# A change to a kernel

A Trainium2 kernel in Tile for eight cores. Each change is traced through the code before it is run; then its result is given, and at the end why.

## The inputs

From the reference program:

~~~python
kernel_name = 'mk_conv_preact_d1_conv_nchw8_9882b9'
_drawn_inputs = setup_float32
def setup_float32(seed: int = 0):
    np.random.seed(seed)
    _w = jnp.asarray
    def _rec_inputs():
        import jax
        import jax.numpy as jnp
        _gk = jax.random.key(0)
        x = -0.000125 + 0.9999 * jax.random.normal(jax.random.fold_in(_gk, 1), (32, 8, 256, 512), jnp.float32)
        return x
    x = _rec_inputs()
    def _L0_conv_setup():
        import jax, jax.numpy as jnp
        import numpy as np
        T, B, N, D = (32, 8, 256, 512)
        TAU = 2.0
        VTH = 1.0
        ALPHA = 4.0
        def _spike(v):
            s = jax.nn.sigmoid(ALPHA * v)
            return s + jax.lax.stop_gradient((v > 0).astype(v.dtype) - s)
        key = jax.random.key(0)
        k0, k1, k2 = jax.random.split(key, 3)
        scale = 1.0 / np.sqrt(D)
        return {'x': jax.random.normal(k0, (T, B, N, D), jnp.float32), 'tr_mx': jnp.zeros((B, N, D), jnp.float32), 'W_lif': jax.random.normal(k1, (D, D), jnp.float32) * scale, 'b_lif': jnp.zeros((D,), jnp.float32), 'W_rec': jax.random.normal(k2, (D, D), jnp.float32) * scale, 'b_rec': jnp.zeros((D,), jnp.float32)}
    _L0_conv_all = _L0_conv_setup()
    _L0_conv_in = {k: v for k, v in _L0_conv_all.items() if k in ('tr_mx', 'W_lif', 'b_lif', 'W_rec', 'b_rec', )}
    del _L0_conv_all
    return {
        "x": x,
        "L0_conv_tr_mx": _L0_conv_in["tr_mx"],
        "L0_conv_W_lif": _L0_conv_in["W_lif"],
        "L0_conv_b_lif": _L0_conv_in["b_lif"],
        "L0_conv_W_rec": _L0_conv_in["W_rec"],
        "L0_conv_b_rec": _L0_conv_in["b_rec"],
    }
def setup_float32(seed=0):
    import zlib
    import numpy as np
    out = dict(_drawn_inputs(seed))
    spreads = {'L0_conv_tr_mx': (0.0, 0.587), 'L0_conv_b_lif': (0.0, 0.1), 'L0_conv_b_rec': (0.0, 0.1)}
    factors = {}
    for name, (base, spread) in spreads.items():
        noise = np.random.default_rng([zlib.crc32(name.encode()), seed]).standard_normal(out[name].shape)
        drawn = base * np.exp(spread * noise) if base else spread * noise
        out[name] = jnp.asarray(drawn.astype(out[name].dtype))
    for name, factor in factors.items():
        out[name] = (out[name] * factor).astype(out[name].dtype)
    return out
def setup_inputs():
    return {k: jnp.asarray(v).astype(jnp.bfloat16) for k, v in setup_float32(0).items()}
~~~

## The kernel

This version passes the check below.

~~~python
import ml_dtypes
import numpy as np
from concourse import bass, mybir
from concourse.libnrt import (
    PhysicalAddress,
    get_dma_mask_from_physical,
    logical_to_physical_core_id,
)
A = mybir.AluOpType
AF = mybir.ActivationFunctionType
ET = mybir.EngineType
BF = mybir.dt.bfloat16
F32 = mybir.dt.float32
T, B, N, D = 32, 8, 256, 512
NARM = 256
RING = 5
EARLY = 12
CHUNK = 2
BATCHES = [1, 1] + [2] * 15
LOCAL = 6
POW = 2
OUTSTANDING = 2
LEAD = 7
XT = 18
def input_shard_spec():
    return {
        "x": (None, ("core_a", "core_b"), None, None),
        "L0_conv_tr_mx": (("core_a", "core_b", "hbm"), None, None),
    }
def _consts():
    c = np.zeros((128, 40), np.float32)
    c[:, 0:32] = 2.0 ** np.arange(32)[None, :]
    c[:, 32] = 1.0
    c[65, 33] = -1.0
    return c
def _constb():
    c = np.zeros((128, 384), np.float32)
    c[:, 0:128] = np.eye(128)
    c[:, [128 + 64, 128 + 65, 128 + 96]] = -1.0
    c[:, [256 + 0, 256 + 32]] = 1.0
    return c.astype(ml_dtypes.bfloat16)
def _sel():
    s = np.zeros((8, 8, 128), np.float32)
    for r in range(8):
        s[r, 2 * (r // 2) : 2 * (r // 2) + 2, :] = 1.0 / (2 * N * D)
    return s.reshape(64, 128)
def kernel(tc, ins, outs):
    nc = tc.nc
    x, out = ins["x"], outs[0]
    consts = nc.inline_tensor(_consts(), name="gn_consts")
    constb = nc.inline_tensor(_constb(), name="gn_constb")
    seld = nc.inline_tensor(_sel(), name="gn_sel")
    batch_of, starts = {}, []
    t0 = 0
    for j, n in enumerate(BATCHES):
        starts.append(t0)
        for t in range(t0, t0 + n):
            batch_of[t] = j
        t0 += n
    with (
        tc.tile_pool(name="const", bufs=1) as cp,
        tc.tile_pool(name="work", bufs=2) as wp,
        tc.tile_pool(name="pst", bufs=1, space=bass.MemoryType.PSUM) as pst,
        tc.tile_pool(name="ps1", bufs=2, space=bass.MemoryType.PSUM) as ps1,
        tc.tile_pool(name="ps2", bufs=2, space=bass.MemoryType.PSUM) as ps2,
        tc.tile_pool(name="pss", bufs=1, space=bass.MemoryType.PSUM) as pss,
    ):
        ring = [cp.tile([128, 8, 2 * D], BF, name=f"ring{i}") for i in range(RING)]
        recvs = {j: cp.tile([8, 2 * n], F32, name=f"recv{j}") for j, n in enumerate(BATCHES) if starts[j] >= LOCAL}
        xs, xo = {}, {}
        cst = cp.tile([128, 40], F32, name="cst")
        onesn = cp.tile([128, 128], F32, name="onesn")
        half = cp.tile([128, 32], F32, name="half")
        cbf = cp.tile([128, 384], BF, name="cbf")
        sel = cp.tile([8, 128], F32, name="sel")
        wlh = [cp.tile([128, 2, D], BF, name=f"wl{k}") for k in range(2)]
        wl = [wlh[k // 2][:, k % 2, :] for k in range(4)]
        ones1 = cp.tile([128, 1], BF, name="ones1")
        both0 = cp.tile([128, 2, 2 * D], BF, name="both0")
        wr = cp.tile([128, 4, D], BF, name="wr")
        bl = cp.tile([1, D], BF, name="bl")
        br = cp.tile([128, 2, D], BF, name="br")
        lst = cp.tile([128, D], BF, name="lst")
        warm = wp.tile([128, 512], BF, name="warm", tag="ja", bufs=1)
        ident = cbf[:, 0:128]
        mem = cp.tile([128, 2 * D], BF, name="mem", tag="xx", bufs=XT)
        for t in range(T):
            if t < EARLY:
                xs[t] = cp.tile([128, 2 * D], BF, name=f"x{t}", tag="xx", bufs=XT)
            else:
                xs[t] = cp.tile([128, 2 * D], BF, name=f"x{t}")
        chunks = [list(range(t, min(T, t + CHUNK))) for t in range(EARLY, T, CHUNK)]
        def load_x(t):
            src = x[t, bass.ds(own, 1)].rearrange("o (p q) d -> p (o q d)", q=2)
            nc.sync.dma_start(out=xs[t][:], in_=src)
        def load_other(t):
            src = x[t, bass.ds(1 - own, 1)].rearrange("o (p q) d -> p (o q d)", q=2)
            xo[t] = wp.tile([128, 2 * D], BF, name=f"xo{t}", tag="xo", bufs=4)
            nc.sync.dma_start(out=xo[t][:], in_=src)
        with (
            tc.collective(
                replica_groups=[list(range(8))],
                shared_outs=[r[:] for r in ring] + [r[:] for r in recvs.values()] + [xs[t][:] for t in range(EARLY, T)],
                sems=len(recvs) + 2 * RING + 2 + len(chunks),
            ) as cc,
            tc.manual_schedule(),
        ):
            sems = list(cc.sems)
            st_sems = {j: sems.pop() for j in recvs}
            arr_sems = [sems.pop() for _ in range(RING)]
            credits = [sems.pop() for _ in range(RING)]
            fed = [sems.pop() for _ in chunks]
            told = sems.pop()
            arr_half = sems.pop()
            parts = {}
            negm, rstd, rs2, R = {}, {}, {}, {}
            def part(j, o=""):
                if (j, o) not in parts:
                    parts[j, o] = cp.tile([128, 2 * BATCHES[j]], F32, name=f"part{o}{j}")
                return parts[j, o]
            def add_up(t, src, o="", on_dve=False):
                j = batch_of[t]
                i = t - starts[j]
                p = part(j, o)[:, i : i + 1]
                if on_dve:
                    jd = wp.tile([128, 2 * D], BF, name="jd", bufs=1)
                    nc.vector.tensor_scalar(jd[:], src[:], 1.0, 0.0, op0=A.mult, op1=A.add, accum_out=p)
                else:
                    ja = wp.tile([128, 2 * D], BF, name="ja", bufs=1)
                    nc.scalar.activation(ja[:], src[:], AF.Identity, accum_out=p)
            def sum_other(t):
                j = batch_of[t]
                i = t - starts[j]
                sums = pss.tile([128, 1], F32, name="sums", tag="st")
                for c in range(8):
                    nc.tensor.matmul(
                        sums[:], xo[t][:, c * 128 : (c + 1) * 128], ones1[:], start=(c == 0), stop=(c == 7)
                    )
                nc.vector.tensor_copy(part(j, "o")[:, i : i + 1], sums[:])
            def square_up(t, src, o=""):
                j = batch_of[t]
                n, i = BATCHES[j], t - starts[j]
                ja = wp.tile([128, 2 * D], BF, name="ja", bufs=1)
                nc.scalar.activation(ja[:], src[:], AF.Square, accum_out=part(j, o)[:, n + i : n + i + 1])
            def stats_send(j):
                n = BATCHES[j]
                loc = pss.tile([1, 2 * n], F32, name="loc", tag="st")
                nc.tensor.matmul(loc[:], cst[:, 32:33], part(j)[:], start=True, stop=True)
                mine = cp.tile([1, 2 * n], F32, name=f"mine{j}")
                nc.scalar.copy(mine[:], loc[:])
                inc = cc.remote_dma_broadcast_einops(
                    recvs[j][:], mine[:], remote_sem=st_sems[j], repeat="R p f -> S (R p) f"
                )
                cc.wait_inc(st_sems[j], inc, acquire=[recvs[j][:]])
            def stats_finish(j):
                n, s0 = BATCHES[j], starts[j]
                tot = pss.tile([128, 2 * n], F32, name="tot", tag="st")
                if s0 < LOCAL:
                    nc.tensor.matmul(tot[:], onesn[:], part(j)[:], start=True, stop=False)
                    nc.tensor.matmul(tot[:], onesn[:], part(j, "o")[:], start=False, stop=True)
                else:
                    nc.tensor.matmul(tot[:], sel[:], recvs[j][:], start=True, stop=True)
                ms = cp.tile([128, 2 * n], F32, name=f"ms{j}")
                m, e2 = ms[:, 0:n], ms[:, n : 2 * n]
                nm = cp.tile([128, n], F32, name=f"nm{j}")
                ve = cp.tile([128, n], F32, name=f"ve{j}")
                rd = cp.tile([128, n], F32, name=f"rd{j}")
                r2 = cp.tile([128, n], F32, name=f"r2{j}")
                sd = cp.tile([128, n], F32, name=f"sd{j}")
                rr = cp.tile([128, n], BF, name=f"rr{j}")
                for i in range(n):
                    t = s0 + i
                    negm[t] = nm[:, i : i + 1]
                    rstd[t] = rd[:, i : i + 1]
                    rs2[t] = r2[:, i : i + 1]
                    R[t] = rr[:, i : i + 1]
                nc.vector.tensor_copy(ms[:], tot[:])
                yield
                nc.vector.scalar_tensor_tensor(ve[:], m, -1.0, m, op0=A.mult, op1=A.mult)
                nc.vector.tensor_scalar(nm[:], m, -1.0, None, op0=A.mult)
                yield
                nc.vector.tensor_tensor(ve[:], ve[:], e2, op=A.add)
                nc.vector.tensor_copy(rr[64:128, :], ms[64:128, 0:n])
                yield
                nc.vector.tensor_scalar(ve[:], ve[:], 0.0, 1e-5, op0=A.max, op1=A.add)
                nc.vector.tensor_tensor(rr[96:128, :], ms[96:128, 0:n], rr[96:128, :], op=A.subtract)
                if s0 < POW:
                    nc.gpsimd.tensor_tensor(rd[:], ve[:], half[:, 0:n], op=A.pow)
                    yield
                    nc.vector.tensor_tensor(rr[0:64, :], ve[0:64, :], rd[0:64, :], op=A.mult)
                    nc.vector.tensor_tensor(sd[:], ve[:], rd[:], op=A.mult)
                    nc.vector.tensor_tensor(r2[:], rd[:], cst[:, s0 : s0 + n], op=A.mult)
                else:
                    nc.scalar.activation(sd[:], ve[:], AF.Sqrt)
                    yield
                    nc.vector.tensor_copy(rr[0:64, :], sd[0:64, :])
                    nc.vector.reciprocal(rd[:], sd[:])
                    yield
                    nc.vector.tensor_tensor(r2[:], rd[:], cst[:, s0 : s0 + n], op=A.mult)
                nc.vector.tensor_tensor(rr[32:64, :], sd[32:64, :], rr[32:64, :], op=A.subtract)
            pending = []
            def small(k=1):
                for _ in range(k):
                    while pending:
                        try:
                            next(pending[0])
                            break
                        except StopIteration:
                            pending.pop(0)
            half_a, half_b = range(2), range(2, 4)
            xT, xm, p1, g = {}, {}, {}, {}
            state = {}
            def transposed(block):
                pt = pst.tile([128, 4, 256], BF, name="pt")
                for k in range(4):
                    for q in range(2):
                        a = q * D + k * 128
                        nc.tensor.transpose(pt[:, k, q * 128 : (q + 1) * 128], block(slice(a, a + 128)), ident)
                return pt
            def first(t):
                if t == 0:
                    pt = transposed(lambda c: both0[:, bass.ds(own_pe, 1), c].rearrange("p o f -> p (o f)"))
                else:
                    pt = transposed(lambda c: xs[t][:, c])
                xT[t] = cp.tile([128, 4, 256], BF, name=f"xT{t}", tag="xx", bufs=XT)
                i = t - starts[batch_of[t]]
                total = part(batch_of[t])[:, i : i + 1]
                if t == 0:
                    nc.vector.tensor_copy(xT[t][:], pt[:])
                elif t == 1:
                    nc.vector.tensor_scalar(xT[t][:], pt[:], 1.0, 0.0, op0=A.mult, op1=A.add, accum_out=total)
                else:
                    nc.scalar.activation(xT[t][:], pt[:], AF.Identity, accum_out=total)
            def center(t):
                xm[t] = wp.tile([128, 4, 256], BF, name="xm")
                if t == 0:
                    nc.gpsimd.tensor_scalar(xm[t][:], xT[t][:], negm[t], None, op0=A.add)
                    return
                nc.scalar.activation(xm[t][:], xT[t][:], AF.Identity, bias=negm[t])
            def shifted(t):
                src = xs[t][:]
                if t == 0:
                    src = both0[:, bass.ds(own_pool, 1), :].rearrange("p o f -> p (o f)")
                nc.gpsimd.tensor_tensor(xs[t][:], src, br[:].rearrange("p q d -> p (q d)"), op=A.add)
            def product_raw(t, part=range(4)):
                if t not in p1:
                    p1[t] = ps1.tile([128, 4, 256], F32, name="p1")
                for e in part:
                    for k in range(4):
                        nc.tensor.matmul(
                            p1[t][:, e, :],
                            wl[k][:, e * 128 : (e + 1) * 128],
                            xT[t][:, k, :],
                            start=(k == 0 and e % 2 == 0),
                            stop=False,
                        )
            def product_bias(t):
                for e in range(4):
                    nc.tensor.matmul(
                        p1[t][:, e, :],
                        lst[:, e * 128 : (e + 1) * 128],
                        R[t].broadcast_to([128, 256]),
                        start=False,
                        stop=(e % 2 == 1),
                    )
            def charge(t):
                Y = wp.tile([128, 4, 256], F32, name="Y", bufs=1)
                nc.vector.scalar_tensor_tensor(Y[:], p1[t][:], rs2[t], state["u"][:], op0=A.mult, op1=A.add)
                state["Y"] = Y
            def gate(t):
                g[t] = wp.tile([128, 4, 256], BF, name="g")
                nc.vector.scalar_tensor_tensor(
                    g[t][:], state["Y"][:], float(2.0 ** (t + 1)), xm[t][:], op0=A.is_le, op1=A.mult
                )
            def reset(t):
                u = wp.tile([128, 4, 256], F32, name="u", bufs=1)
                nc.vector.scalar_tensor_tensor(
                    u[:], state["Y"][:], float(2.0 ** (t + 1)), state["Y"][:], op0=A.is_le, op1=A.mult
                )
                state["u"] = u
            p2s = {}
            def second(t, halves=range(2)):
                for q in halves:
                    p2 = ps2.tile([128, D], F32, name="p2")
                    for k in range(4):
                        nc.tensor.matmul(
                            p2[:], g[t][:, k, q * 128 : (q + 1) * 128], wr[:, k, :], start=(k == 0), stop=(k == 3)
                        )
                    p2s[t, q] = p2
            def final(t, q):
                nc.vector.scalar_tensor_tensor(
                    ring[t % RING][:, 0, q * D : (q + 1) * D],
                    p2s.pop((t, q))[:],
                    rstd[t],
                    xs[t][:, q * D : (q + 1) * D],
                    op0=A.mult,
                    op1=A.add,
                )
            def phys(lg, r, par):
                return PhysicalAddress.from_phys(logical_to_physical_core_id(lg - lg % 8 + r, par, trn_type="TRN2"))
            def engines_for(me, peers):
                masks = {i: get_dma_mask_from_physical(me.phys, peers[i].phys) for i in range(1, 8)}
                engs = {}
                for i in sorted(masks, key=lambda i: bin(masks[i]).count("1")):
                    engs[i] = next(e for e in range(16) if masks[i] >> e & 1 and e not in engs.values())
                return engs
            feeds = {c + 4: c for c in range(len(chunks))}
            def ship(t, half=None):
                s, nxt = t % RING, (t + 1) % RING
                slot = ring[s][:] if half is None else ring[s][:, :, half * D : (half + 1) * D]
                arrived = arr_half if half == 0 else arr_sems[s]
                for arm in tc.SwitchCoreId([ET.Pool], n=NARM):
                    lg, par = arm.logical, arm.node_id_4 & 1
                    r = lg % 8
                    peers = [phys(lg, i, par) for i in range(8)]
                    c = feeds.get(t)
                    if c is not None and r == 1:
                        mask = get_dma_mask_from_physical(arm.pa.phys, peers[0].phys)
                        for i in chunks[c]:
                            cc.remote_dma(
                                xs[i][:],
                                xo[i][:],
                                remote_sem=fed[c],
                                pid=peers[0].pnc,
                                routing_id=peers[0].rid,
                                dma_engine_mask=mask,
                            )
                    if c is not None and r == 0:
                        mask = get_dma_mask_from_physical(peers[1].phys, arm.pa.phys)
                        cc.wait_inc(
                            fed[c], len(chunks[c]) * bin(mask).count("1"), acquire=[xs[i][:] for i in chunks[c]]
                        )
                    if r != 0:
                        mask = get_dma_mask_from_physical(arm.pa.phys, peers[0].phys)
                        if t >= RING:
                            cc.wait_inc(credits[s], 1, block_collective=True)
                        cc.remote_dma(
                            slot[:, r, :],
                            slot[:, 0, :],
                            remote_sem=arrived,
                            pid=peers[0].pnc,
                            routing_id=peers[0].rid,
                            dma_engine_mask=mask,
                        )
                    else:
                        if half == 0:
                            cc.wait_entry_barrier(synchronizes=[ring[s][:]])
                        if RING <= t + 1 < T:
                            engs = engines_for(arm.pa, peers)
                            cc.remote_sem_update(
                                credits[nxt],
                                pid=peers[1].pnc,
                                routing_id=peers[1].rid,
                                dma_engine_mask=1 << engs[1],
                                release=[ring[nxt][:]],
                                local_sem=told,
                            )
                            cc.remote_dma_fused(
                                [
                                    bass.RemoteDMATransfer(
                                        dma_engine_mask=1 << engs[i],
                                        srcs=[],
                                        dsts=[
                                            bass.Dst(None, rid=peers[i].rid, pnc=peers[i].pnc, write_sem=credits[nxt].sem)
                                        ],
                                        alu_op=bass.HOSTGEN_ALU_COPY,
                                    )
                                    for i in range(2, 8)
                                ],
                                local_sem=told,
                            )
                        if t == T - 1:
                            cc.wait_inc(told, 7 * (T - RING), block_collective=True)
                        tot = sum(bin(get_dma_mask_from_physical(p.phys, peers[0].phys)).count("1") for p in peers[1:])
                        cc.wait_inc(arrived, tot, acquire=[slot])
            pieces = []
            def store(t, half=None):
                slot = ring[t % RING][:]
                dst = out[t].rearrange("b (p q) d -> p b (q d)", q=2)
                with tc.If(pid == 0):
                    for i in range(2 if half is None else 1):
                        if half is None:
                            part = (slice(None), slice(4 * i, 4 * i + 4), slice(None))
                        else:
                            part = (slice(None), slice(None), slice(half * D, half * D + D))
                        if len(pieces) >= OUTSTANDING:
                            nc.sync.keepalive_nop([nc.sync.lower_ap(pieces[-OUTSTANDING])])
                        nc.sync.dma_start(out=dst[part], in_=slot[part])
                        pieces.append(dst[part])
            wld = ins["L0_conv_W_lif"][:, :].rearrange("(h k p) e -> h p k e", p=128, k=2)
            nc.scalar.dma_start(out=cbf[:], in_=constb[:, :])
            for i in range(2):
                nc.sync.dma_start(out=both0[:, i, :], in_=x[0, i].rearrange("(p q) d -> p (q d)", q=2))
            for k in range(2):
                nc.scalar.dma_start(out=wlh[k][:], in_=wld[k])
            nc.sync.dma_start(out=mem[:], in_=ins["L0_conv_tr_mx"][0].rearrange("(p q) d -> p (q d)", q=2))
            nc.gpsimd.dma_start(out=cst[:], in_=consts[:, :])
            nc.gpsimd.dma_start(out=bl[:], in_=ins["L0_conv_b_lif"][:].rearrange("(o d) -> o d", o=1))
            pid = nc.sync.partition_id()
            own = pid % 2
            own_pe = nc.tensor.partition_id() % 2
            own_pool = nc.gpsimd.partition_id() % 2
            nc.vector.memset(warm[:], 0.0)
            nc.vector.memset(onesn[:], 1.0 / (2 * N * D))
            nc.vector.memset(half[:], -0.5)
            nc.vector.memset(ones1[:], 1.0)
            wact = cp.tile([128, 8], F32, name="wact")
            nc.vector.memset(wact[:], 0.0)
            nc.scalar.activation(wact[:], wact[:], AF.Sqrt)
            load_x(1)
            load_other(1)
            nc.sync.dma_start(out=wr[:], in_=ins["L0_conv_W_rec"][:, :].rearrange("(k p) e -> p k e", p=128))
            nc.sync.dma_start(
                out=br[:],
                in_=ins["L0_conv_b_rec"][:].rearrange("(o q d) -> o q d", o=1, q=1).broadcast_to([128, 2, D]),
            )
            load_x(2)
            load_other(2)
            load_x(3)
            load_other(3)
            nc.sync.dma_start(out=sel[:], in_=seld[bass.ds(pid * 8, 8), :])
            load_x(4)
            load_other(4)
            for t in range(5, EARLY):
                load_x(t)
            wps = ps2.tile([128, D], F32, name="p2")
            for i in range(5):
                nc.tensor.matmul(wps[:], warm[:, 0:128], warm[:], start=True, stop=True)
            add_up(0, both0[:, 0, :], "", True)
            square_up(0, both0[:, 0, :])
            add_up(0, both0[:, 1, :], "o", True)
            first(0)
            square_up(0, both0[:, 1, :], "o")
            rows = ps2.tile([128, D], F32, name="p2")
            nc.tensor.matmul(rows[:], cbf[0:1, 256:384], bl[:], start=True, stop=False)
            fin = stats_finish(0)
            for k in range(4):
                nc.tensor.matmul(rows[:], cbf[:, 128:256], wl[k], start=False, stop=(k == 3))
                if k == 1:
                    for _ in range(4):
                        next(fin)
            rowh = wp.tile([128, D], BF, name="rowh", tag="jd", bufs=1)
            nc.scalar.copy(rowh[:], rows[:])
            nc.vector.scalar_tensor_tensor(lst[:], rowh[:], cst[:, 33:34], rows[:], op0=A.mult, op1=A.add)
            for _ in fin:
                pass
            center(0)
            product_raw(0, half_a)
            memt = transposed(lambda c: mem[:, c])
            u0 = wp.tile([128, 4, 256], F32, name="u", bufs=1)
            nc.scalar.activation(u0[:], memt[:], AF.Copy)
            state["u"] = u0
            product_raw(0, half_b)
            product_bias(0)
            square_up(1, xs[1])
            square_up(1, xo[1], "o")
            def paced(t):
                if t < 3 or t - 3 >= len(chunks):
                    return
                c = chunks[t - 3]
                nc.sync.keepalive_nop([nc.sync.lower_ap(xm[t][:])])
                with tc.If(pid != 0):
                    for i in c:
                        load_x(i)
                for i in c:
                    xo[i] = wp.tile([128, 2 * D], BF, name=f"xo{i}", tag="xo", bufs=4)
                with tc.If(pid == 1):
                    for i in c:
                        nc.sync.dma_start(out=xo[i][:], in_=x[i, 0].rearrange("(p q) d -> p (q d)", q=2))
            def ship_out(t, half=None):
                ship(t, half)
                store(t, half)
            def finish(t):
                pending.append(stats_finish(batch_of[t]))
                small()
            def square_own(*ts):
                for t in ts:
                    if t < T:
                        square_up(t, xs[t])
            def square_other(t):
                square_up(t, xo[t], "o")
            def take(*ts):
                for t in ts:
                    if t < T:
                        first(t)
            def tell(t):
                if t < T and t >= LOCAL and (t == T - 1 or batch_of[t + 1] != batch_of[t]):
                    stats_send(batch_of[t])
            add_up(1, xo[1], "o", True)
            charge(0)
            first(1)
            gate(0)
            finish(1)
            shifted(0)
            product_raw(1, half_a)
            second(0, [0])
            small(3)
            square_up(2, xs[2])
            square_up(2, xo[2], "o")
            reset(0)
            center(1)
            final(0, 0)
            ship_out(0, 0)
            small(9)
            product_raw(1, half_b)
            product_bias(1)
            take(2)
            second(0, [1])
            sum_other(2)
            shifted(1)
            square_own(3)
            square_other(3)
            charge(1)
            gate(1)
            final(0, 1)
            ship_out(0, 1)
            take(3)
            product_raw(2, half_a)
            sum_other(3)
            finish(2)
            second(1, [0])
            small(3)
            shifted(2)
            square_own(4)
            center(2)
            take(4)
            product_raw(2, half_b)
            reset(1)
            small(9)
            product_bias(2)
            final(1, 0)
            second(1, [1])
            square_other(4)
            load_other(5)
            charge(2)
            final(1, 1)
            ship_out(1)
            sum_other(4)
            product_raw(3)
            product_bias(3)
            shifted(3)
            square_own(5)
            take(5)
            square_other(5)
            gate(2)
            sum_other(5)
            second(2)
            reset(2)
            center(3)
            final(2, 0)
            finish(4)
            shifted(4)
            take(6)
            square_own(6)
            charge(3)
            small(1)
            final(2, 1)
            ship_out(2)
            paced(3)
            product_raw(4)
            take(7)
            gate(3)
            small(2)
            square_own(7)
            center(4)
            second(3, [0])
            tell(7)
            reset(3)
            small(9)
            product_bias(4)
            second(3, [1])
            final(3, 0)
            shifted(5)
            take(8)
            square_own(8)
            charge(4)
            final(3, 1)
            ship_out(3)
            paced(4)
            product_raw(5)
            product_bias(5)
            take(9)
            square_own(9)
            gate(4)
            second(4)
            tell(9)
            center(5)
            reset(4)
            final(4, 0)
            shifted(6)
            take(10)
            square_own(10)
            charge(5)
            final(4, 1)
            ship_out(4)
            paced(5)
            finish(6)
            product_raw(6)
            take(11)
            small(2)
            gate(5)
            small()
            second(5)
            center(6)
            square_own(11)
            reset(5)
            take(12)
            square_own(12)
            tell(11)
            small(9)
            product_bias(6)
            final(5, 0)
            shifted(7)
            for t in range(6, T):
                if t + 2 < T and starts[batch_of[t + 2]] == t + 2:
                    pending.append(stats_finish(batch_of[t + 2]))
                    steps = (1, 1, 2)
                else:
                    steps = (1, 9, 0)
                charge(t)
                small(steps[0])
                final(t - 1, 1)
                small(steps[1])
                ship_out(t - 1)
                paced(t)
                if t + 1 < T:
                    product_raw(t + 1)
                    product_bias(t + 1)
                if t + 2 < T:
                    shifted(t + 2)
                take(t + LEAD)
                square_own(t + LEAD)
                gate(t)
                second(t)
                if t + 1 < T:
                    center(t + 1)
                tell(t + LEAD)
                small(steps[2])
                reset(t)
                final(t, 0)
            final(T - 1, 1)
            ship_out(T - 1)
~~~

## The check

Each version is built for the chip and then run in the instruction-level simulator with its race detector on. The run must end, and the outputs must be finite and agree with the reference within bounds. A version can fail by a data race, a semaphore race, a deadlock, NaN or inf, wrong values, a read of memory that it has not written, or a refusal by the build. The simulator fills memory that was never written with NaN and refuses most reads of bytes that still belong to an earlier tile. Tile gives a tile its slot at its first write; tiles of one tag take their slots in the order in which the code first writes them, while other ready work may be reordered; a deadlock over slots is found when the kernel is built.

## Change 1, to the kernel above

~~~diff
--- before.py
+++ after.py
@@ -81,7 +81,7 @@
         bl = cp.tile([1, D], BF, name="bl")
         br = cp.tile([128, 2, D], BF, name="br")
         lst = cp.tile([128, D], BF, name="lst")
-        warm = wp.tile([128, 512], BF, name="warm", tag="ja", bufs=1)
+        warm = cp.tile([128, 128], BF, name="warm")
         ident = cbf[:, 0:128]
         mem = cp.tile([128, 2 * D], BF, name="mem", tag="xx", bufs=XT)
         for t in range(T):
@@ -128,15 +128,19 @@
                 else:
                     ja = wp.tile([128, 2 * D], BF, name="ja", bufs=1)
                     nc.scalar.activation(ja[:], src[:], AF.Identity, accum_out=p)
-            def sum_other(t):
-                j = batch_of[t]
-                i = t - starts[j]
-                sums = pss.tile([128, 1], F32, name="sums", tag="st")
-                for c in range(8):
+            def sum_both(j):
+                n = BATCHES[j]
+                sums = pss.tile([128, n], F32, name="sums", tag="st")
+                todo = [(i, src[starts[j] + i], c) for i in range(n) for src in (xs, xo) for c in range(8)]
+                for k, (i, src, c) in enumerate(todo):
                     nc.tensor.matmul(
-                        sums[:], xo[t][:, c * 128 : (c + 1) * 128], ones1[:], start=(c == 0), stop=(c == 7)
+                        sums[:, i : i + 1],
+                        src[:, c * 128 : (c + 1) * 128],
+                        ones1[:],
+                        start=(k == 0),
+                        stop=(k == len(todo) - 1),
                     )
-                nc.vector.tensor_copy(part(j, "o")[:, i : i + 1], sums[:])
+                nc.vector.tensor_copy(part(j)[:, 0:n], sums[:])
             def square_up(t, src, o=""):
                 j = batch_of[t]
                 n, i = BATCHES[j], t - starts[j]
@@ -228,7 +232,9 @@
                 if t == 0:
                     nc.vector.tensor_copy(xT[t][:], pt[:])
                 elif t == 1:
-                    nc.vector.tensor_scalar(xT[t][:], pt[:], 1.0, 0.0, op0=A.mult, op1=A.add, accum_out=total)
+                    nc.vector.tensor_copy(xT[t][:], pt[:])
+                elif t < LOCAL:
+                    nc.scalar.activation(xT[t][:], pt[:], AF.Copy)
                 else:
                     nc.scalar.activation(xT[t][:], pt[:], AF.Identity, accum_out=total)
             def center(t):
@@ -242,11 +248,11 @@
                 if t == 0:
                     src = both0[:, bass.ds(own_pool, 1), :].rearrange("p o f -> p (o f)")
                 nc.gpsimd.tensor_tensor(xs[t][:], src, br[:].rearrange("p q d -> p (q d)"), op=A.add)
-            def product_raw(t, part=range(4)):
+            def product_raw(t, part=range(4), ks=range(4)):
                 if t not in p1:
                     p1[t] = ps1.tile([128, 4, 256], F32, name="p1")
                 for e in part:
-                    for k in range(4):
+                    for k in ks:
                         nc.tensor.matmul(
                             p1[t][:, e, :],
                             wl[k][:, e * 128 : (e + 1) * 128],
@@ -391,9 +397,9 @@
             nc.scalar.dma_start(out=cbf[:], in_=constb[:, :])
             for i in range(2):
                 nc.sync.dma_start(out=both0[:, i, :], in_=x[0, i].rearrange("(p q) d -> p (q d)", q=2))
-            for k in range(2):
-                nc.scalar.dma_start(out=wlh[k][:], in_=wld[k])
-            nc.sync.dma_start(out=mem[:], in_=ins["L0_conv_tr_mx"][0].rearrange("(p q) d -> p (q d)", q=2))
+            nc.scalar.dma_start(out=wlh[0][:], in_=wld[0])
+            nc.sync.dma_start(out=wlh[1][:], in_=wld[1])
+            nc.scalar.dma_start(out=mem[:], in_=ins["L0_conv_tr_mx"][0].rearrange("(p q) d -> p (q d)", q=2))
             nc.gpsimd.dma_start(out=cst[:], in_=consts[:, :])
             nc.gpsimd.dma_start(out=bl[:], in_=ins["L0_conv_b_lif"][:].rearrange("(o d) -> o d", o=1))
             pid = nc.sync.partition_id()
@@ -404,6 +410,8 @@
             nc.vector.memset(onesn[:], 1.0 / (2 * N * D))
             nc.vector.memset(half[:], -0.5)
             nc.vector.memset(ones1[:], 1.0)
+            for j in range(1, len(BATCHES) - len(recvs)):
+                nc.vector.memset(part(j, "o")[:, 0 : BATCHES[j]], 0.0)
             wact = cp.tile([128, 8], F32, name="wact")
             nc.vector.memset(wact[:], 0.0)
             nc.scalar.activation(wact[:], wact[:], AF.Sqrt)
@@ -423,36 +431,40 @@
             load_other(4)
             for t in range(5, EARLY):
                 load_x(t)
-            wps = ps2.tile([128, D], F32, name="p2")
-            for i in range(5):
-                nc.tensor.matmul(wps[:], warm[:, 0:128], warm[:], start=True, stop=True)
+            def busy(n):
+                wps = ps2.tile([128, D], F32, name="p2")
+                for _ in range(n):
+                    nc.tensor.matmul(wps[:], warm[:], warm[:, 0:1].broadcast_to([128, D]), start=True, stop=True)
+            busy(6)
             add_up(0, both0[:, 0, :], "", True)
             square_up(0, both0[:, 0, :])
             add_up(0, both0[:, 1, :], "o", True)
             first(0)
             square_up(0, both0[:, 1, :], "o")
+            busy(4)
             rows = ps2.tile([128, D], F32, name="p2")
             nc.tensor.matmul(rows[:], cbf[0:1, 256:384], bl[:], start=True, stop=False)
             fin = stats_finish(0)
-            for k in range(4):
+            for k in range(2):
+                nc.tensor.matmul(rows[:], cbf[:, 128:256], wl[k], start=False, stop=False)
+            product_raw(0, ks=(0, 1))
+            for _ in range(4):
+                next(fin)
+            for k in range(2, 4):
                 nc.tensor.matmul(rows[:], cbf[:, 128:256], wl[k], start=False, stop=(k == 3))
-                if k == 1:
-                    for _ in range(4):
-                        next(fin)
             rowh = wp.tile([128, D], BF, name="rowh", tag="jd", bufs=1)
             nc.scalar.copy(rowh[:], rows[:])
             nc.vector.scalar_tensor_tensor(lst[:], rowh[:], cst[:, 33:34], rows[:], op0=A.mult, op1=A.add)
             for _ in fin:
                 pass
             center(0)
-            product_raw(0, half_a)
+            square_up(1, xs[1])
             memt = transposed(lambda c: mem[:, c])
             u0 = wp.tile([128, 4, 256], F32, name="u", bufs=1)
             nc.scalar.activation(u0[:], memt[:], AF.Copy)
             state["u"] = u0
-            product_raw(0, half_b)
+            product_raw(0, ks=(2, 3))
             product_bias(0)
-            square_up(1, xs[1])
             square_up(1, xo[1], "o")
             def paced(t):
                 if t < 3 or t - 3 >= len(chunks):
@@ -486,12 +498,14 @@
             def tell(t):
                 if t < T and t >= LOCAL and (t == T - 1 or batch_of[t + 1] != batch_of[t]):
                     stats_send(batch_of[t])
-            add_up(1, xo[1], "o", True)
             charge(0)
             first(1)
+            sum_both(1)
             gate(0)
+            busy(3)
             finish(1)
             shifted(0)
+            take(2)
             product_raw(1, half_a)
             second(0, [0])
             small(3)
@@ -499,43 +513,39 @@
             square_up(2, xo[2], "o")
             reset(0)
             center(1)
+            small(9)
             final(0, 0)
             ship_out(0, 0)
-            small(9)
             product_raw(1, half_b)
             product_bias(1)
-            take(2)
             second(0, [1])
-            sum_other(2)
             shifted(1)
             square_own(3)
             square_other(3)
             charge(1)
-            gate(1)
+            take(3)
             final(0, 1)
             ship_out(0, 1)
-            take(3)
-            product_raw(2, half_a)
-            sum_other(3)
+            sum_both(2)
             finish(2)
+            gate(1)
+            product_raw(2)
             second(1, [0])
             small(3)
             shifted(2)
             square_own(4)
             center(2)
-            take(4)
-            product_raw(2, half_b)
             reset(1)
             small(9)
             product_bias(2)
+            second(1, [1])
+            take(4)
             final(1, 0)
-            second(1, [1])
             square_other(4)
             load_other(5)
             charge(2)
             final(1, 1)
             ship_out(1)
-            sum_other(4)
             product_raw(3)
             product_bias(3)
             shifted(3)
@@ -543,8 +553,8 @@
             take(5)
             square_other(5)
             gate(2)
-            sum_other(5)
             second(2)
+            sum_both(3)
             reset(2)
             center(3)
             final(2, 0)
~~~

### Trace

1. The hunks in order.
 - `warm` moves from the `ja` tag (`[128, 512]`) to its own `cp` tile, `[128, 128]`.
 - `sum_other(t)` becomes `sum_both(j)`: one PSUM tile `sums` `[128, n]` on tag `st`, over `xs` and `xo`, copied to `part(j)[:, 0:n]`.
 - `first` for t = 1 to 5 loses `accum_out`.
 - `product_raw` gains `ks`.
 - `wlh[1]` goes to the sync queue, `mem` to the scalar queue.
 - A loop memsets `part(j, "o")[:, 0:n]`.
 - `busy(n)` is called three times (6, 4, 3).
 - The prologue splits `product_raw(0)` by k around `fin`.
 - `add_up(1, xo[1])` and all `sum_other` calls go; `sum_both(1..3)` come in.
 - `take(2)`, `take(3)`, `take(4)`, `gate(1)`, `product_raw(2)`, a `small(9)` and `second(1, [1])` move.

2. Space, in bytes per partition, rounding small tiles to 32. Ring 5 × 16384 = 81920. The fixed constants (`recvs` 416, `cst` 160, `onesn` 512, `half` 128, `cbf` 768, `sel` 512, `wlh` 4096, `ones1` 32, `both0` 4096, `wr` 4096, `bl` 1024, `br` 2048, `lst` 1024) make 18912. Tag `xx` 18 × 2048 = 36864; `xs[12..31]` 40960. Work: `jd` 2048, `ja` 2048, `xo` 8192, `xm` 4096, `Y` 4096, `u` 4096, `g` 4096 = 28672. Sum 207328. The `part` tiles 21 × 32 = 672, `mine` 416, seven statistics tiles × 17 × 32 = 3808, `wact` 32: 212256. The new `warm` adds 256 (the `ja` slot stays 2048): 212512. The Trainium skill gives about 208 KiB usable, about 212,800, so about 300 bytes remain. Any hidden reservation is not printed; the sum fits.

3. PSUM: `pst` 1 bank, `ps1` 2 × 2, `ps2` 2, `pss` 1, total 8, as before. `sums` at n = 2 is 8 bytes, within its bank.

4. Does one `start` serve two columns? For j = 2, `todo` has 2 × 2 × 8 = 32 entries; k = 0 starts, k = 31 stops. The first matmul clears the bits of the bank on all four quadrants and writes column 0. Entries 1 to 15 add to column 0. Entry 16 writes column 1 without `start`: its bits are clear, so it overwrites; 17 to 31 add. The Trainium skill's PSUM page states this idiom for disjoint columns. No other group uses the `st` bank before the copy, since the pool has one slot.

5. Are the sums right? Each matmul leaves in partition m the sum over p of column c·128+m; eight chunks cover 1024 columns, for both sources. `stats_finish` adds `part(j)` and `part(j, "o")` through `onesn`. The "o" sums are zeroed: `recvs` holds the batches with start ≥ 6, 13 of 17, so `range(1, 4)` covers j = 1, 2, 3. Batch 0 keeps both `add_up` calls. Square columns still come from `square_up`, own and other: t = 1 before `charge(0)`, 2 and 3 before `finish(2)`, 4 and 5 before `finish(4)`. Every column is written.

6. Does `sum_both` read an `xs` already shifted by `br` in place? `sum_both(1)` precedes `shifted(1)`. `sum_both(2)` follows `shifted(1)` and precedes `shifted(2)`, with `shifted(3)` later still. `sum_both(3)` follows `shifted(3)` and precedes `shifted(4)`. All read raw data. The moved `take` calls: `take(4)` follows `shifted(2)` but precedes `shifted(4)`; `take(2)` and `take(3)` are likewise earlier than their shifts.

7. Tag `xo`, 4 slots: xo1 to xo4, then xo5 by `load_other(5)` waits on xo1, whose last readers, `sum_both(1)` and its square, are earlier in code. `paced(3)` brings xo12 and xo13 after all readers of xo2 and xo3. No cycle.

8. Tag `xx`, 18 slots, in first-write order: `mem`, x1 to x11 (12), xT0, xT1, x0 by `shifted(0)`, xT2, xT3, xT4 (18). xT5 needs a release; `memt` has read `mem` long before `take(5)`. Later takes find xT0 and so on released by earlier products. Moving `mem` to the scalar queue keeps it first.

9. `product_raw(0, ks=(0, 1))`: e0 k0 starts bank 0, e0 k1 adds, e1 k0 overwrites clear bits, e1 k1 adds; e2 and e3 do the same in the next bank. `ks=(2, 3)` never starts and adds; `product_bias(0)` stops. The `rows` group lies in a `ps2` bank, `tot` in `pss`, so no `start` between them clears these bits.

10. `fin`: batch 0 takes the `pow` branch with exactly four yields; four `next` calls reach past the pow, and the final loop ends it before `product_bias(0)` reads `R[0]`. `negm[0]` precedes `center(0)`. For batch 1, `finish` plus `small(3)` make four, and `small(9)` ends it before `product_bias(1)`. For batch 2, `small(9)` ends five yields before `product_bias(2)`.

11. `ps2`: w(6) slot A, w(4) B, `rows` A, w(3) B, p2(0,0) A, p2(0,1) B. p2(0,0) waits on the readers of `rows`, earlier in code. p2(1,0) needs `final(0, 0)` and p2(1,1) needs `final(0, 1)`; both precede. `second(2)` follows both finals of t = 1. `busy` reads `warm` after its memset; its moving operand uses the `broadcast_to` form also used on `R[t]`, 512 columns of fp32, one bank.

12. `gate(1)` is later, but `charge(1)` holds `Y` until `reset(1)`, which follows, and `charge(2)` comes after that. `xm[1]` is written by `center(1)`; `center(2)` takes the slot of `xm[0]`, freed by `gate(0)`. `second(1, [0])` follows `gate(1)`. Cross-core calls change only in that `small(9)` now precedes the first `final` and `ship_out`; that finishes local work and increments no semaphore.

13. New operands: ACT Copy from PSUM bf16 to SBUF is the form that `u0` uses; `tensor_copy` from PSUM is legal for VectorE. `sums` has fp32 output from bf16 inputs, and `ones1` is set before.

14. Nothing found fails. The riskiest access is `sum_both` reading `xs[t]`, which `shifted` overwrites in place; `sum_both(3)` standing ahead of `shifted(4)` closes it. The tight spot is the roughly 300 bytes of space. A pass is forecast.

Verdict before the run: it passes the check (chance of passing: 88 in 100).

### Result

The version passed the check.

## Why change 1 passed

A near version deadlocked:

~~~text
concourse.bass_interp.DeadlockException: Deadlock detected!
Tile ja_241 (needed by I-242, InstActivation from kernel.py::148) is waiting for a slot of tag 'ja' (without tag= or offset=, a tile's tag is its name) of pool 'work' (bufs=1); all of that tag's slots are held by warm_143.
If the tiles on a line above must be live at the same time, raise bufs= for their tag or give some of them another tag.
Core 0, ins I-258, InstActivation from kernel.py::148 deadlocked waiting for instruction I-242, InstActivation from kernel.py::148 to start in instruction I-258
[cut]
~~~

From that version to this one:

~~~diff
--- before.py
+++ after.py
@@ -82,5 +82,5 @@
         br = cp.tile([128, 2, D], BF, name="br")
         lst = cp.tile([128, D], BF, name="lst")
-        warm = wp.tile([128, 512], BF, name="warm", tag="ja", bufs=1)
+        warm = cp.tile([128, 128], BF, name="warm")
         ident = cbf[:, 0:128]
         mem = cp.tile([128, 2 * D], BF, name="mem", tag="xx", bufs=XT)
@@ -432,8 +432,8 @@
             for t in range(5, EARLY):
                 load_x(t)
-            wps = ps2.tile([128, D], F32, name="p2")
             def busy(n):
+                wps = ps2.tile([128, D], F32, name="p2")
                 for _ in range(n):
-                    nc.tensor.matmul(wps[:], warm[:, 0:128], warm[:], start=True, stop=True)
+                    nc.tensor.matmul(wps[:], warm[:], warm[:, 0:1].broadcast_to([128, D]), start=True, stop=True)
             busy(6)
             add_up(0, both0[:, 0, :], "", True)
~~~

In the version before this change, `warm` shared tag `ja` (`bufs=1`). That was harmless because its five matmuls, its only readers, stood ahead of `add_up(0, both0[:, 0, :], "", True)` and the first `square_up`, so the slot could be released before `ja` was written. This change adds `busy(4)` and `busy(3)`, which read `warm` again later. The line that keeps this safe is `warm = cp.tile([128, 128], BF, name="warm")`, a slot of its own.

The near version kept `tag="ja"`. Its message says `ja_241` waits while the slot is "held by warm_143". The message is cut, so the rest of the cycle is likely:
- `square_up(0, both0[:, 0, :])` needs the slot.
- `warm` keeps it until `busy(3)`.
- On the TensorEngine `busy(3)` stands behind the `tot` matmuls of `stats_finish(0)`, which read `part(0)`.
- `square_up(0, ...)` fills `part(0)`.

`busy(4)` alone stands ahead of `tot` and would not close this cycle (not run). I-258 is likely the second `square_up(0, ...)`, stuck behind I-242.

The deciding rule comes from the message and the code: a slot passes on only after the last use of its tile, read or write, here the reads of `warm` by `busy(3)`. The two versions also differ in where `wps` is allocated, which the message does not blame.

On a chip. No chip run of this version is shown, and a pass in the simulator leaves that open.

The trace in hindsight. One clause is too narrow: step 12 says that cross-core calls change only by `small(9)`, but `take(2)` also moved ahead of `ship_out(0, 0)`, and around `ship_out(0, 1)` `take(3)` moved ahead and `gate(1)` behind; none of these writes a `ring` slot, so its conclusion stands. Steps 4, 5 and 6 close the sums: 32 matmuls with one start, "o" sums zeroed for batches 1 to 3, and `sum_both(3)` ahead of `shifted(4)`. The space sum recounts to 212512, leaving about 300 of about 212,800; the build's success shows that the sum fits. What is missing is the tag `ja`: step 1 records the move of `warm` and step 11 its memset, but no step asks why later `busy` calls need `warm` off a one-slot tag. Steps 7, 8 and 11 walk `xo`, `xx` and `ps2` correctly, and step 12 `xm` and `Y`.

To carry over. When a change adds later reads of a tile that shares a `bufs=1` tag, check whether the next tile of that tag feeds work standing ahead of those reads on their engine.
